# A change to a kernel

A Trainium2 kernel in Tile for eight cores. Each change is traced through the code before it is run; then its result is given, and at the end why.

## The inputs

From the reference program:

~~~python
kernel_name = 'mk_seq_preln_d1_jaxref_r8_93c2b7'
_drawn_inputs = setup_float32
def setup_float32(seed: int=0):
    np.random.seed(seed)
    _w = jnp.asarray
    def _L0_attn_setup():
        import jax, jax.numpy as jnp
        import numpy as np
        B, T, D = (2, 256, 128)
        H, DH = (16, 64)
        BASE = 10000.0
        def _rotate_half(u):
            u1, u2 = (u[..., :u.shape[-1] // 2], u[..., u.shape[-1] // 2:])
            return jnp.concatenate((-u2, u1), axis=-1)
        def _rope_cos_sin(seq_len, dim, dtype):
            inv_freq = 1.0 / BASE ** (jnp.arange(0, dim, 2, dtype=jnp.float32) / dim)
            t = jnp.arange(seq_len, dtype=jnp.float32)
            freqs = jnp.einsum('i,j->ij', t, inv_freq)
            emb = jnp.concatenate((freqs, freqs), axis=-1)
            return (emb.astype(dtype), jnp.cos(emb).astype(dtype), jnp.sin(emb).astype(dtype))
        key = jax.random.key(0)
        k1, k2, k3 = jax.random.split(key, 3)
        x = jax.random.normal(k1, (B, T, D), dtype=jnp.float32)
        qkv_w = jax.random.normal(k2, (3 * H * DH, D), dtype=jnp.float32) * np.sqrt(2.0 / (3 * H * DH))
        out_w = jax.random.normal(k3, (D, H * DH), dtype=jnp.float32) * np.sqrt(2.0 / D)
        return {'x': x, 'qkv_w': qkv_w, 'out_w': out_w}
    _L0_attn_in = _L0_attn_setup()
    def _L0_ffn_setup():
        import jax, jax.numpy as jnp
        import numpy as np
        CAPACITY_FACTOR = 1.25
        key = jax.random.key(0)
        ks = jax.random.split(key, 6)
        B, S, H, E = (4, 512, 128, 8)
        scale = 1.0 / np.sqrt(H)
        return {'tokens': jax.random.normal(ks[0], (B, S, H), dtype=jnp.float32), 'gate_w': jax.random.normal(ks[1], (E, H), dtype=jnp.float32) * scale, 'w1': jax.random.normal(ks[2], (E, H, H), dtype=jnp.float32) * scale, 'b1': jax.random.normal(ks[3], (E, H), dtype=jnp.float32) * 0.01, 'w2': jax.random.normal(ks[4], (E, H, H), dtype=jnp.float32) * scale, 'b2': jax.random.normal(ks[5], (E, H), dtype=jnp.float32) * 0.01}
    _L0_ffn_in = _L0_ffn_setup()
    _d = {'L0_attn_x': _L0_attn_in['x'], 'L0_attn_qkv_w': _L0_attn_in['qkv_w'], 'L0_attn_out_w': _L0_attn_in['out_w'], 'L0_ffn_gate_w': _L0_ffn_in['gate_w'], 'L0_ffn_w1': _L0_ffn_in['w1'], 'L0_ffn_b1': _L0_ffn_in['b1'], 'L0_ffn_w2': _L0_ffn_in['w2'], 'L0_ffn_b2': _L0_ffn_in['b2']}
    _x0 = _d['L0_attn_x']
    _d['L0_attn_x'] = jax.random.normal(jax.random.fold_in(jax.random.key(0), 1), (2, 1024, 128), dtype=_x0.dtype)
    del _x0
    return _d
def setup_float32(seed=0):
    import zlib
    import numpy as np
    out = dict(_drawn_inputs(seed))
    spreads = {}
    factors = {}
    for name, (base, spread) in spreads.items():
        noise = np.random.default_rng([zlib.crc32(name.encode()), seed]).standard_normal(out[name].shape)
        drawn = base * np.exp(spread * noise) if base else spread * noise
        out[name] = jnp.asarray(drawn.astype(out[name].dtype))
    for name, factor in factors.items():
        out[name] = (out[name] * factor).astype(out[name].dtype)
    return out
def setup_inputs():
    return {k: jnp.asarray(v).astype(jnp.bfloat16) for k, v in setup_float32(0).items()}
~~~

## The kernel

This version passes the check below. Parts that the changes do not touch are left out, as marked.

~~~python
import numpy as np
import ml_dtypes
import concourse.bass as bass
import concourse.tile as tile
from concourse import mybir
BF = mybir.dt.bfloat16
F32 = mybir.dt.float32
I32 = mybir.dt.int32
ALU = mybir.AluOpType
ACTF = mybir.ActivationFunctionType
AX = mybir.AxisListType
P = 128
T = 1024
CH = 512
NCH = 2
GROUPS = [list(range(8))]
ENG = {mybir.EngineType.PE, mybir.EngineType.Activation, mybir.EngineType.DVE, mybir.EngineType.SP}
TOP = 70.0
KNEE = 2.4
CAP = 320.0
CHUNKS = [(0, 512, 128), (512, 384, 96), (896, 128, 0)]
def input_shard_spec():
    return {
        "L0_attn_x": ("core_a", None, None),
        "L0_attn_out_w": (None, ("core_b", "hbm")),
    }
# ... lines 27 to 40 left out
def kernel(tc, ins, outs):
# ... lines 42 to 48 left out
    with tc.sbuf_pool(name="const", bufs=1) as cp, tc.sbuf_pool(name="work", bufs=1) as wp, \
            tc.psum_pool(name="ps", bufs=1) as pp:
        def big(name, dt=F32):
            return pp.tile([P, 2, CH] if dt == F32 else [P, 2048], dt, name=name, tag="S", bufs=2)
        def mid(name, dt=F32):
            return pp.tile([P, CH] if dt == F32 else [P, 1024], dt, name=name, tag="M", bufs=2)
        xr = cp.tile([P, 8, P], BF, name="xr")
        cs = cp.tile([P, NCH, 2, CH], BF, name="cs")
        ow = cp.tile([P, 256], BF, name="ow")
        gw = cp.tile([8, P], BF, name="gw")
# ... lines 59 to 63 left out
        wt = cp.tile([P, 3, 256], BF, name="wt")
# ... lines 65 to 73 left out
        for k, (q0, n, m) in enumerate(CHUNKS[:2]):
            t = cp.tile([m, P], BF, name=f"xo{k}")
# ... lines 76 to 78 left out
        idb = cp.tile([P, P], BF, name="idb")
        nc.gpsimd.memset(idb[:], 1.0)
        nc.gpsimd.affine_select(out=idb[:], in_=idb[:], pattern=[[1, P]], compare_op=ALU.is_equal, fill=0.0, base=0, channel_multiplier=-1)
        wz = cp.tile([P, CH], BF, name="wz")
        nc.vector.memset(wz[:].bitcast(F32), 0.0)
        epst = cp.tile([P, 1], F32, name="epst")
        nc.vector.memset(epst[:], 1e-5)
        idr = cp.tile([P, P], BF, name="idr")
        nc.gpsimd.memset(idr[:], 1.0)
        nc.gpsimd.affine_select(out=idr[:].rearrange("p (g u c) -> p g u c", u=2, c=16), in_=idr[:].rearrange("p (g u c) -> p g u c", u=2, c=16),
                                pattern=[[32, 4], [-16, 2], [1, 16]], compare_op=ALU.is_equal, fill=0.0, base=16, channel_multiplier=-1)
        idp = cp.tile([P, P], BF, name="idp")
        nc.gpsimd.memset(idp[:], 1.0)
        nc.gpsimd.affine_select(out=idp[:].rearrange("p (g t) -> p g t", g=4), in_=idp[:].rearrange("p (g t) -> p g t", g=4),
                                pattern=[[1, 4], [4, 32]], compare_op=ALU.is_equal, fill=0.0, base=0, channel_multiplier=-1)
        cen = cp.tile([P, P], BF, name="cen")
        nc.gpsimd.memset(cen[:], -1.0 / P)
        nc.gpsimd.affine_select(out=cen[:], in_=cen[:], pattern=[[1, P]], compare_op=ALU.not_equal, fill=1.0 - 1.0 / P, base=0, channel_multiplier=-1)
        msk = cp.tile([P, P], BF, name="msk")
        nc.gpsimd.memset(msk[:], 0.0)
        nc.gpsimd.affine_select(out=msk[:], in_=msk[:], pattern=[[1, P]], compare_op=ALU.is_ge, fill=-1.0e30, base=0, channel_multiplier=-1)
        wrm = big("wrm")
        for i in range(7):
            nc.tensor.matmul(wrm[:, 0], wz[:, 0:P], wz[:], start=True, stop=True)
        qz = [[cp.tile([P, 2, CH], BF, name=f"qz{p}{c}") for c in range(NCH)] for p in range(2)]
        for c in range(NCH):
            for p in range(2):
                e = nc.vector if c == 0 else nc.gpsimd
                e.memset(qz[p][c][64:128, 0, :].bitcast(F32), 0.0)
                e.memset(qz[p][c][0:64, 1, :].bitcast(F32), 0.0)
        kt = [[cp.tile([P, CH], BF, name=f"kt{p}{c}") for c in range(NCH)] for p in range(2)]
        va = [cp.tile([P, 4, 4, 65], BF, name=f"va{c}") for c in range(NCH)]
        ones = cp.tile([P, 2], BF, name="ones")
        kneem = cp.tile([P, P], BF, name="kneem")
        nc.gpsimd.memset(kneem[:], 4.0 / KNEE / TOP)
        rcs = cp.tile([P, 3, 16], F32, name="rcs")
        wT = cp.tile([P, 3, 256], BF, name="wT")
        wR = cp.tile([P, 2, 256], BF, name="wR")
        def weights_q():
            wps = big("wps", BF)
            for i in range(4):
                nc.tensor.transpose(wps[:, i * P:(i + 1) * P], wt[:, i // 2, (i % 2) * P:(i % 2 + 1) * P], idb[:])
            return wps
        def weights_r():
            wrp = big("wrp")
            for i in range(4):
                nc.tensor.matmul(wrp[:, 0, i * P:(i + 1) * P], wt[:, i // 2, (i % 2) * P:(i % 2 + 1) * P], idr[:], start=True, stop=True)
            return wrp
        fsc = cp.tile([P, 1], F32, name="fsc")
        def bound1():
            ps = [pp.tile([P, 2 * P], F32, name=f"gram{p}", tag="acc", bufs=2) for p in range(2)]
            for s in range(2):
                for h in range(2):
                    for p in range(2):
                        w = wt[64 * p:64 * p + 64, s, h * P:(h + 1) * P]
                        nc.tensor.matmul(ps[p][:, s * P:(s + 1) * P], w, w, start=(h == 0), stop=(h == 1), skip_group_check=True)
            return ps
        def bound2(ps):
            smb = wp.tile([P, 2], BF, name="sqb")
            for p in range(2):
                sq = wp.tile([P, 2 * P], BF, name=f"sq{p}")
                with nc.allow_low_precision(reason="a bound"):
                    nc.scalar.activation(sq[:], ps[p][:], ACTF.Square, accum_out=smb[:, p:p + 1])
            return smb
        def bound2b(smb):
            ps = mid("gram2")
            for p in range(2):
                nc.tensor.matmul(ps[:, 0:1], kneem[:], smb[:, p:p + 1], start=(p == 0), stop=(p == 1))
            return ps
        def bound3(ps):
            nc.vector.tensor_scalar(fsc[:], ps[:, 0:1], 8.0 * KNEE / TOP, 1.0, ALU.add, ALU.max)
            nc.vector.reciprocal(fsc[:], fsc[:])
        def bound4():
            nc.gpsimd.tensor_scalar(snd[2][:, 0, 72:73], fsc[:], 1.0, None, ALU.is_lt)
        def evac_q(wps):
            nc.scalar.copy(wT[:, 0:2].rearrange("d s (p h) -> d s h p", h=2), wps[:, 0:512].rearrange("d (s h p) -> d s h p", s=2, h=2))
        def evac_r(wrp):
            nc.scalar.copy(wR[:].rearrange("d s (p h) -> d s h p", h=2), wrp[:, 0].rearrange("d (s h p) -> d s h p", s=2, h=2))
        def weights_v():
            wps = mid("wpv", BF)
            for i in range(2):
                nc.tensor.transpose(wps[:, i * P:(i + 1) * P], wt[:, 2, i * P:(i + 1) * P], idb[:])
            nc.scalar.copy(wT[:, 2].rearrange("d (p h) -> d h p", h=2), wps[:, 0:256].rearrange("d (h p) -> d h p", h=2))
        xT = [cp.tile([P, CH], BF, name=f"xT{c}") for c in range(NCH)]
        st = [wp.tile([P, 4, 6], F32, name=f"st{c}") for c in range(NCH)]
        mv = [wp.tile([P, 4, 2], F32, name=f"mv{c}") for c in range(NCH)]
        rs = [wp.tile([P, 4], F32, name=f"rs{c}") for c in range(NCH)]
        xl = [wp.tile([P, 4, P], BF, name=f"xl{c}") for c in range(NCH)]
        def bn(c, ii):
            for i in ii:
                nc.vector.bn_stats(st[c][:, i], xr[:, 4 * c + i])
        def aggr(c):
            for i in range(4):
                nc.vector.bn_aggr(mv[c][:, i], st[c][:, i])
        def rstd(c):
            nc.scalar.activation(rs[c][:], mv[c][:, :, 1], ACTF.Ln, bias=epst[:])
            nc.scalar.activation(rs[c][:], rs[c][:], ACTF.Exp, scale=-0.5)
        def norm(c):
            for i in range(4):
                e = nc.vector if c == 0 else nc.gpsimd
                e.tensor_scalar(xl[c][:, i], xr[:, 4 * c + i], mv[c][:, i, 0:1], rs[c][:, i:i + 1], ALU.subtract, ALU.mult)
        def xtrans(c):
            tp = mid(f"tp{c}", BF) if c == 0 else pp.tile([P, CH], BF, name="tp1", tag="acc", bufs=2)
            for i in range(4):
                nc.tensor.transpose(tp[:, i * P:(i + 1) * P], xl[c][:, i], idb[:])
            if c == 0:
                nc.vector.tensor_copy(xT[c][:], tp[:, 0:CH])
            else:
                nc.vector.tensor_scalar(xT[c][:], tp[:, 0:CH], fsc[:], None, ALU.mult)
        def proj(c, p, s):
            m = wp.tile([P, 2, CH], BF, name=f"m{c}{p}{s}", tag="m", bufs=4)
            raw = c == 0 and (s == 0 or p == 1)
            if c == 0:
                ps = big(f"pj{c}{p}{s}")
                parts = [ps[:, 0], ps[:, 1]]
            else:
                parts = [mid(f"pj{c}{p}{s}{u}")[:] for u in range(2)]
            for u, w in enumerate((wT, wR)):
                nc.tensor.matmul(parts[u], w[:, s, p * P:(p + 1) * P], xT[c][:], start=True, stop=True)
            if raw:
                src = wp.tile([P, 2, CH], BF, name=f"raw{c}{p}{s}", tag="raw", bufs=3)
                if s == 0:
                    nc.scalar.mul(src[:], ps[:], fsc[:])
                else:
                    nc.scalar.copy(src[:], ps[:])
            def rest(e=nc.vector, mid=None):
                if c == 0:
                    nc.vector.tensor_tensor(m[:], (src if raw else ps)[:], cs[:, c], ALU.mult)
# ... lines 207 to 217 left out
        def vproj(c):
            nc.gpsimd.memset(va[c][:, :, :, 64:65], 1.0)
            o = va[c][:, :, :, 0:64]
            evac = nc.scalar.copy if c == 0 else nc.vector.tensor_copy
            rest = []
            for b in range(2):
                ps = pp.tile([P, 2, 256], F32, name=f"pv{c}{b}", tag="M", bufs=2)
                for i in range(2):
                    nc.tensor.matmul(ps[:, i], xT[c][:, (2 * b + i) * P:(2 * b + i + 1) * P], wT[:, 2], start=True, stop=True)
                rest.append(lambda b=b, ps=ps, evac=evac if b == 0 else nc.scalar.copy: evac(o[:, 2 * b:2 * b + 2], ps[:].rearrange("p i (h d) -> p i h d", h=4)))
            return rest
        OT = [[cp.tile([P, n], BF, name=f"OT{p}{k}") for k, (q0, n, m) in enumerate(CHUNKS)] for p in range(2)]
        def spread(ot, m):
            return ot.rearrange("e (g t) -> e t g", g=4 if m else 1)
        class Attend:
# ... lines 233 to 248 left out
            def step(self, js):
                n, nt, t0, c, off, nh, heads, hb, tg = self.n, self.nt, self.t0, self.c, self.off, self.nh, self.heads, self.hb, self.tg
                ps = big(f"s{tg}{js[0]}")
                pt = wp.tile([P, 2, CH], BF, name=f"p{tg}{js[0]}", tag="pt", bufs=10)
# ... lines 253 to 272 left out
                for d in diag:
                    dg = pt[:, :, d:d + P]
                    nc.gpsimd.affine_select(out=dg, in_=dg, pattern=[[0, 2], [1, P]], compare_op=ALU.is_ge,
                                            fill=0.0, base=0, channel_multiplier=-1)
            def av(self, js):
                nt, t0, heads, hb = self.nt, self.t0, self.heads, self.hb
                if self.accs is None:
                    self.accs = [pp.tile([P, hb, nt, 65], F32, name=f"acc{self.tg}{b}", tag="acc", bufs=2) for b in range(self.per)]
                blk = self.blk[js]
                for j in js:
                    for i in range(max(0, j - t0), nt):
                        for a, h in enumerate(heads):
                            nc.tensor.matmul(self.accs[a // hb][:, a % hb, i, :], blk[j, a, i], va[j // 4][:, j % 4, h, :],
                                             start=(j == 0 and i == 0 and a % hb == 0), stop=(j == t0 + i), skip_group_check=True)
            def steps(self):
                return [(self, js) for js in self.js]
            def fin(self):
                k, n, nt, nh, heads, hb, tg = self.k, self.n, self.nt, self.nh, self.heads, self.hb, self.tg
                o = wp.tile([P, nt, nh, 64], BF, name=f"o{tg}")
                for b, acc in enumerate(self.accs):
                    rc = rcs[:, k, (heads[0] + b * hb) * nt:(heads[0] + (b + 1) * hb) * nt].rearrange("p (h i) -> p h i", i=nt).unsqueeze(3)
                    nc.vector.reciprocal(rc, acc[:, :, :, 64:65])
                    nc.vector.tensor_tensor(o[:, :, b * hb:(b + 1) * hb, :].rearrange("p i h d -> p h i d"), acc[:, :, :, 0:64],
                                            rc.to_broadcast([P, hb, nt, 64]), ALU.mult)
                self.o = o
            def tr(self):
                k, n, nt, nh, heads, tg, o = self.k, self.n, self.nt, self.nh, self.heads, self.tg, self.o
                for pr in range(nh // 2):
                    p = heads[2 * pr] // 2
                    tp = mid(f"ot{tg}{pr}", BF)
                    for i in range(nt):
                        dst = tp[:, 0:P] if k == 2 else tp[:, 0:n].rearrange("e (g t) -> e g t", g=4)[:, :, i * 32:(i + 1) * 32]
                        nc.tensor.transpose(dst, o[:, i, 2 * pr:2 * pr + 2].rearrange("p h d -> p (h d)"), idb[:] if k == 2 else idp[:])
                    if k == 2 and pr == 1:
                        nc.scalar.copy(OT[p][k][:], tp[:, 0:n])
                    else:
                        nc.vector.tensor_copy(OT[p][k][:], tp[:, 0:n])
        every = []
        def exchange(dst, src, **pat):
            sem = cc.sems[every.index(dst)]
            inc = cc.remote_dma_broadcast_einops(dst[:], src, remote_sem=sem, **pat)
            cc.wait_inc(sem, inc, acquire=[dst[:]])
        SW = [72, 72, 74]
        snd = [cp.tile([m or P, 8 if m else 1, w], F32, name=f"snd{k}") for k, ((q0, n, m), w) in enumerate(zip(CHUNKS, SW))]
        rx = [cp.tile([m or P, 8, w], F32, name=f"rx{k}") for k, ((q0, n, m), w) in enumerate(zip(CHUNKS, SW))]
        xg = cp.tile([P, 2, 8], F32, name="xg")
        xgl = cp.tile([P, 2, 8], F32, name="xgl")
        def outproj(k):
            q0, n, m = CHUNKS[k]
            m_ = m or P
            if k == 1:
                pb = big("op1")
                ps = [pb[:, b, 0:272].rearrange("p (i d) -> p i d", d=136) for b in range(2)]
            else:
                ps = [pp.tile([P, 2, 136], F32, name=f"op{k}{b}", tag="M", bufs=2)[:] for b in range(2 if m else 1)]
            for i in range(4 if m else 1):
                o = ps[i // 2][0:m_, i % 2]
                for p in range(2):
                    lt = OT[p][k][:, i * m_:(i + 1) * m_]
                    nc.tensor.matmul(o[:, :], lt, oT[:, p, 0:136], start=(p == 0), stop=False, skip_group_check=True)
                    nc.tensor.matmul(o[:, 128:136], lt, oT[:, p, 136:144], start=False, stop=(p == 1), skip_group_check=True)
            if k == 1:
                v = pb[0:m, :, 0:272].rearrange("p b (i d) -> p b i d", d=136)
                o = snd[k][:, bass.ds(hs, 4)].rearrange("p (b i) w -> p b i w", b=2)
                nc.scalar.copy(o[:, :, :, 0:64].bitcast(BF), v[:, :, :, 0:128])
                nc.scalar.copy(o[:, :, :, 64:72], v[:, :, :, 128:136])
            elif m:
                for b in range(2):
                    e, h0 = nc.vector.tensor_copy, hv
                    e(snd[k][:, bass.ds(h0 + 2 * b, 2), 0:64].bitcast(BF), ps[b][0:m_, :, 0:128])
                    e(snd[k][:, bass.ds(h0 + 2 * b, 2), 64:72], ps[b][0:m_, :, 128:136])
            else:
                nc.scalar.copy(snd[k][:, 0, 0:64].bitcast(BF), ps[0][:, 0, 0:128])
                nc.scalar.copy(snd[k][:, 0, 64:72], ps[0][:, 0, 128:136])
                pat = dict(repeat="R P F -> S P R F")
                src = snd[k][:, 0]
            if m:
                pat = dict(rearrange="R P S F -> S P R F")
                src = snd[k][:]
            exchange(rx[k], src, **pat)
        x1 = [cp.tile([m, 64], F32, name=f"x1{k}") for k, (q0, n, m) in enumerate(CHUNKS[:2])]
        oh = cp.tile([P, 8], F32, name="oh")
        aoh = cp.tile([P, 8, 8], F32, name="aoh")
        allx = [cp.tile([m, 8, 64], F32, name=f"allx{k}") for k, (q0, n, m) in enumerate(CHUNKS[:2])]
        lgs = [cp.tile([m, 8], F32, name=f"lg{k}") for k, (q0, n, m) in enumerate(CHUNKS[:2])]
        def top2(dst, lg, tg, m):
            m8 = wp.tile([m, 8], F32, name=f"m8{tg}")
            nc.vector.max(m8[:], lg)
            nc.vector.tensor_scalar(dst, lg, m8[:, 1:2], None, ALU.is_ge)
        def finish_gate(k):
            q0, n, m = CHUNKS[k]
            lg = lgs[k]
            nc.vector.tensor_reduce(lg[:], rx[k][:, bass.ds(hv, 4), 64:72].rearrange("p r e -> p e r"), axis=AX.X, op=ALU.add)
            nc.vector.tensor_tensor(lg[:], lg[:], xg[0:m, k], ALU.add)
            top2(oh[0:m, 4 * k:4 * k + 4].bitcast(BF), lg[:], k, m)
            if k == 1:
                exchange(aoh, oh[:], repeat="R P F -> S P R F")
        def finish(k):
            q0, n, m = CHUNKS[k]
            xp = big(f"xp{k}")[:, 0]
            nc.tensor.matmul(xp[0:m, 0:P], idb[0:m, 0:m], xo[k][:], start=True, stop=False)
            for r in range(8):
                nc.tensor.matmul(xp[0:m, 0:P], idb[0:m, 0:m], rx[k][:, r, 0:64].bitcast(BF), start=False, stop=(r == 7))
            nc.scalar.copy(x1[k][:].bitcast(BF), xp[0:m, 0:P])
            exchange(allx[k], x1[k][:], repeat="R P F -> S P R F")
            for b in range(2):
                nc.sync.dma_start(out=out[b, q0:q0 + n].rearrange("(p g) d -> p g d", p=m), in_=allx[k][:, 4 * b:4 * b + 4].bitcast(BF))
        xl1 = cp.tile([P, 2, P], BF, name="xl1")
        ohl = cp.tile([P, 2, 8], BF, name="ohl")
        lgl = cp.tile([P, 2, 8], F32, name="lgl")
        tot = cp.tile([1, 8], F32, name="tot")
        def last_chunk(xl1, ohl, lgl):
            xp = mid("xpl")
            for b in range(2):
                nc.tensor.matmul(xp[:, b * P:(b + 1) * P], idb[:], xlast[:, 4 * b], start=True, stop=False)
                for r in range(4):
                    nc.tensor.matmul(xp[:, b * P:(b + 1) * P], idb[:], rx[2][:, 4 * b + r, 0:64].bitcast(BF), start=False, stop=(r == 3))
            nc.scalar.copy(xl1[:], xp[:, 0:256].rearrange("p (b d) -> p b d", b=2))
            nc.scalar.dma_start(out=out[:, 896:1024].rearrange("b p d -> p b d"), in_=xl1[:])
            nc.vector.tensor_reduce(lgl[:], rx[2][:, :, 64:72].rearrange("p (b r) e -> p b e r", r=4), axis=AX.X, op=ALU.add)
            nc.vector.tensor_tensor(lgl[:], lgl[:], xgl[:], ALU.add)
            for b in range(2):
                top2(ohl[:, b], lgl[:, b], f"l{b}", P)
        def count(tot):
            cps = pp.tile([1, P], F32, name="cps", tag="acc", bufs=2)
            nc.tensor.matmul(cps[:], ones[:, 0:1], aoh[:].bitcast(BF), start=True, stop=False, skip_group_check=True)
            nc.tensor.matmul(cps[:, 0:32], ones[:, 1:2], rx[2][:, :, 72:74].bitcast(BF), start=False, stop=False, skip_group_check=True)
            nc.tensor.matmul(cps[:, 0:16], ones[:, 0:1], ohl[:].rearrange("p b e -> p (b e)"), start=False, stop=True, skip_group_check=True)
            nc.vector.tensor_reduce(tot[:], cps[:].rearrange("p (r e) -> p e r", e=8), axis=AX.X, op=ALU.add)
        gT = cp.tile([P, 2, 8], BF, name="gT")
        oT = cp.tile([P, 2, 144], BF, name="oT")
        xlast = cp.tile([P, 8, P], BF, name="xlast")
        gt0 = cp.tile([P, 8], BF, name="gt0")
        xoT = cp.tile([P, 224], BF, name="xoT")
        xlT = cp.tile([P, 256], BF, name="xlT")
        def small_consts():
            nc.gpsimd.memset(ones[:, 0:1], 1.0)
            nc.gpsimd.memset(ones[:, 1:2], -1.0e6)
            for k in range(2):
                nc.gpsimd.memset(snd[k][:], 0.0)
            nc.gpsimd.memset(snd[2][:, 0, 73:74], 0.0)
            nc.gpsimd.memset(oh[:], 0.0)
        def small(name, dt=F32):
            return pp.tile([P, CH], dt, name=name, tag="acc", bufs=2)
        def gate1():
            ps = pp.tile([P, 1024], BF, name="g1", tag="acc", bufs=2)
            for i in range(2):
                nc.tensor.transpose(ps[:, i * P:(i + 1) * P], ow[:, i * P:(i + 1) * P], idb[:])
            nc.tensor.transpose(ps[:, 512:520], gw[:], idb[0:8, 0:8])
            nc.scalar.copy(gt0[:], ps[:, 512:520])
            nc.scalar.copy(oT[:, :, 0:128], ps[:, 0:256].rearrange("p (a b) -> p a b", b=P))
        def hilo(dst_hi, dst_lo, ps):
            nc.vector.tensor_copy(dst_hi, ps)
            nc.vector.tensor_tensor(dst_lo, ps, dst_hi, ALU.subtract)
        def gate2():
            ps = small("g2")
            nc.tensor.matmul(ps[:, 0:8], cen[:], gt0[:], start=True, stop=True)
            hilo(gT[:, 0], gT[:, 1], ps[:, 0:8])
        def gate3():
            ps = small("g3")
            for p in range(2):
                for i in range(2):
                    nc.tensor.matmul(ps[:, p * 8:p * 8 + 8], ow[:, p * P:(p + 1) * P], gT[:, i], start=(i == 0), stop=(i == 1))
            v = ps[:, 0:16].rearrange("p (a b) -> p a b", b=8)
            hilo(oT[:, :, 128:136], oT[:, :, 136:144], v)
        def xo1():
            ps = pp.tile([P, 1024], BF, name="xo1", tag="acc", bufs=2)
            for k in range(2):
                m = CHUNKS[k][2]
                nc.tensor.transpose(ps[:, k * P:k * P + m], xo[k][:], idb[0:m, 0:m])
            nc.vector.tensor_copy(xoT[:], ps[:, 0:224])
        def xo2():
            ps = small("xo2")
            for k in range(2):
                m = CHUNKS[k][2]
                for i in range(2):
                    nc.tensor.matmul(ps[0:m, k * 8:k * 8 + 8], xoT[:, k * P:k * P + m], gT[:, i], start=(i == 0), stop=(i == 1))
            for k in range(2):
                m = CHUNKS[k][2]
                nc.vector.tensor_copy(xg[0:m, k], ps[0:m, k * 8:k * 8 + 8])
        def xl1_():
            ps = pp.tile([P, 1024], BF, name="xl1p", tag="acc", bufs=2)
            for b in range(2):
                nc.tensor.transpose(ps[:, b * P:(b + 1) * P], xlast[:, 4 * b], idb[:])
            nc.vector.tensor_copy(xlT[:], ps[:, 0:256])
        def xl2_():
            ps = small("xl2p")
            for b in range(2):
                for i in range(2):
                    nc.tensor.matmul(ps[:, b * 8:b * 8 + 8], xlT[:, b * P:(b + 1) * P], gT[:, i], start=(i == 0), stop=(i == 1))
            nc.vector.tensor_copy(xgl[:], ps[:, 0:16].rearrange("p (a b) -> p a b", b=8))
        A = {(k, h): Attend(k, [h, h + 1]) for k in (0, 1) for h in (0, 2)}
        A[2] = Attend(2, [0, 1, 2, 3])
        G = [g for a in A.values() for g in a.steps()]
# ... lines 467 to 471 left out
        def S(*gs):
            for g in gs:
                G[g][0].step(G[g][1])
        def V(*gs):
            for g in gs:
                G[g][0].av(G[g][1])
                if g in fins:
                    fins[g].fin()
        every += rx + allx + [aoh, xlast]
        with tc.collective(replica_groups=GROUPS, shared_outs=[t[:] for t in every], sems=len(every)) as cc:
            with tc.manual_schedule(engines=ENG):
# ... lines 483 to 535 left out
                q11 = proj(1, 1, 0)
                q11(nc.gpsimd)
                S(9)
                V(4)
                S(10)
                k11 = proj(1, 1, 1)
                k11(nc.gpsimd)
                S(11)
                V(5)
# ... lines 545 to 568 left out
                A[1, 2].tr()
                outproj(0)
                outproj(1)
                V(18, 19, 20)
                xo1()
                V(21)
                xl1_()
                A[2].tr()
                outproj(2)
                xo2()
                xl2_()
                finish_gate(0)
                finish(0)
                finish_gate(1)
                finish(1)
            last_chunk(xl1, ohl, lgl)
            count(tot)
        tmn = wp.tile([1, 2], F32, name="tmn")
        nc.vector.tensor_reduce(tmn[:, 0:1], tot[:], axis=AX.X, op=ALU.min)
        nc.vector.tensor_scalar(tmn[:, 1:2], tmn[:, 0:1], CAP + 0.5, None, ALU.is_lt)
        redo = cp.tile([1, 1], I32, name="redo")
        nc.vector.scalar_tensor_tensor(redo[:], tmn[:, 0:1], -1.0e5, tmn[:, 1:2], ALU.is_lt, ALU.add)
        tc.no_sync_barrier()
        rv = nc.values_load(redo[0:1, 0:1], min_val=0, max_val=2)
        with tc.If(rv > 0, preferred_fallthrough_block=False):
            with tc.If(rv > 1):
                with tc.sbuf_pool(name="slowa", bufs=1) as sp:
                    zero = sp.tile([P, 2], F32, name="zero")
                    isc = sp.tile([P, 1], F32, name="isc")
                    ivs = sp.tile([P, 1], F32, name="ivs")
                    nc.vector.reciprocal(ivs[:], fsc[:])
                    nc.vector.tensor_scalar(isc[:], ivs[:], 0.125, None, ALU.mult)
                    for p in range(2):
                        nc.vector.tensor_scalar(kt[p][1][:], kt[p][1][:], ivs[:], None, ALU.mult)
                    nc.vector.tensor_scalar(va[1][:, :, :, 0:64], va[1][:, :, :, 0:64], ivs[:], None, ALU.mult)
                    nc.vector.memset(zero[:], 0.0)
                    qa = sp.tile([P, 2, 8, 2, P], BF, name="qa")
                    ka = sp.tile([P, 2 * T], BF, name="ka")
                    vb = sp.tile([P, 4, 8, 65], BF, name="vb")
                    oa = sp.tile([P, 2 * T], BF, name="oa")
                    wm = sp.tile([P, T + 7 * P], BF, name="wm")
                    nc.gpsimd.memset(wm[:], 0.0)
                    nc.gpsimd.affine_select(out=wm[:], in_=wm[:], pattern=[[-1, T + 7 * P]], compare_op=ALU.is_ge, fill=-1.0e30, base=7 * P, channel_multiplier=1)
                    for c in range(NCH):
                        nc.gpsimd.tensor_copy(vb[:, :, 4 * c:4 * c + 4].rearrange("p h j d -> p j h d"), va[c][:])
                        for p in range(2):
                            nc.gpsimd.tensor_copy(ka[:, p * T + c * CH:p * T + (c + 1) * CH], kt[p][c][:])
                            nc.gpsimd.tensor_copy(qa[:, p, 4 * c:4 * c + 4].rearrange("p i a q -> p a i q"), qz[p][c][:].rearrange("p a (i q) -> p a i q", q=P))
                    qf, vf = qa[:].rearrange("p g i a q -> p (g i a q)"), vb[:].rearrange("p h j d -> p (h j d)")
                    with tc.For_i(0, 2, 1) as ip, tc.For_i(0, 8, 1) as ii:
                        so = sp.tile([P, 2, 64], BF, name="so")
                        for a in range(2):
                            ps = big(f"ss{a}")
                            psf = ps[:].rearrange("p a b -> p (a b)")
                            for u in range(2):
                                nc.tensor.matmul(ps[:, u], qf[:, bass.ds(ip * (16 * P) + ii * (2 * P) + a * P, P)], ka[:, bass.ds(ip * T + u * CH, CH)],
                                                 start=True, stop=False, skip_group_check=True)
                                nc.tensor.matmul(ps[:, u], idb[:], wm[:, bass.ds(ii * -P + (7 * P + u * CH), CH)], start=False, stop=True, skip_group_check=True)
                            mx = sp.tile([P, 1], F32, name=f"mx{a}")
                            nc.vector.reduce_max(mx[:], psf, axis=AX.X)
                            nc.vector.tensor_scalar(mx[:], mx[:], isc[:], -1.0, ALU.mult, ALU.mult)
                            sx = sp.tile([P, T], BF, name=f"sx{a}")
                            nc.scalar.activation(sx[:], psf, ACTF.Exp, scale=isc[:], bias=mx[:])
# ... lines 632 to 634 left out
                            sxt = sp.tile([P, T], BF, name=f"sxt{a}")
                            nc.vector.tensor_copy(sxt[:], tp[:])
                            acc = pp.tile([P, 65], F32, name=f"sa{a}", tag="acc", bufs=2)
                            for j in range(8):
                                nc.tensor.matmul(acc[:], sxt[:, j * P:(j + 1) * P], vf[:, bass.ds(ip * 1040 + (a * 520 + j * 65), 65)], start=(j == 0), stop=(j == 7))
                            rc = sp.tile([P, 1], F32, name=f"sr{a}")
                            nc.vector.reciprocal(rc[:], acc[:, 64:65])
                            nc.vector.tensor_scalar(so[:, a], acc[:, 0:64], rc[:], None, ALU.mult)
                        tp = mid("sot", BF)
                        nc.tensor.transpose(tp[:, 0:P], so[:].rearrange("p h d -> p (h d)"), idb[:])
                        nc.vector.tensor_copy(oa[:, bass.ds(ip * T + ii * P, P)], tp[:, 0:P])
                    for p in range(2):
                        for k, (q0, n, m) in enumerate(CHUNKS):
                            nc.gpsimd.tensor_copy(spread(OT[p][k][:], m), oa[:, p * T + q0:p * T + q0 + n].rearrange("e (t g) -> e t g", g=4 if m else 1))
                    nc.vector.tensor_copy(snd[2][:, 0, 72:74], zero[:])
                    with tc.collective(replica_groups=GROUPS, shared_outs=[t[:] for t in every[:6]], sems=6) as cc:
                        for k in range(2):
                            outproj(k)
                            finish_gate(k)
                            finish(k)
                        outproj(2)
                        last_chunk(xl1, ohl, lgl)
                        count(tot)
            with tc.sbuf_pool(name="slowf", bufs=1) as sp:
                w1 = sp.tile([P, 8, P], BF, name="w1")
                w2 = sp.tile([P, 8, P], BF, name="w2")
                b1r = sp.tile([8, P], BF, name="b1r")
                b2r = sp.tile([1, 8, P], BF, name="b2r")
                nc.sync.dma_start(out=w1[:], in_=ins["L0_ffn_w1"].rearrange("e f h -> f e h"))
                nc.sync.dma_start(out=w2[:], in_=ins["L0_ffn_w2"].rearrange("e f h -> f e h"))
                nc.scalar.dma_start(out=b1r[:], in_=ins["L0_ffn_b1"][:, :])
                nc.scalar.dma_start(out=b2r[:].rearrange("o e d -> o (e d)"), in_=ins["L0_ffn_b2"].rearrange("e d -> (e d)").unsqueeze(0))
                one = sp.tile([1, P], BF, name="one")
                nc.vector.memset(one[:], 1.0)
                kp = sp.tile([1, 8], BF, name="kp")
                nc.vector.tensor_scalar(kp[:], tot[:], CAP + 0.5, None, ALU.is_lt)
                kps = mid("kps")
                nc.tensor.matmul(kps[:, 0:8], one[:], kp[:], start=True, stop=True)
                keep = sp.tile([P, 8], F32, name="keep")
                nc.vector.tensor_copy(keep[:], kps[:, 0:8])
                bp = mid("bp", BF)
                nc.tensor.transpose(bp[:, 0:8], b1r[:], idb[0:8, 0:8])
                b1 = sp.tile([P, 8], F32, name="b1")
                nc.vector.tensor_copy(b1[:], bp[:, 0:8])
                toks = [(CHUNKS[k][2], x1[k][:].bitcast(BF), lgs[k][:]) for k in range(2)]
                toks += [(P, xl1[:, b], lgl[:, b]) for b in range(2)]
                fT = sp.tile([P, 4, P], BF, name="fT")
                nc.vector.memset(fT[:], 0.0)
                wts, accs = [], []
                for t, (m, xv, lg) in enumerate(toks):
                    fs = sp.tile([m, 6], F32, name=f"fs{t}")
                    fm = sp.tile([m, 2], F32, name=f"fm{t}")
                    fr = sp.tile([m, 1], F32, name=f"fr{t}")
# ... lines 688 to 691 left out
                    fx = sp.tile([m, P], BF, name=f"fx{t}")
                    nc.vector.tensor_scalar(fx[:], xv, fm[:, 0:1], fr[:], ALU.subtract, ALU.mult)
                    fp_ = mid(f"fp{t}", BF)
                    nc.tensor.transpose(fp_[:, 0:m], fx[:], idb[0:m, 0:m])
                    nc.vector.tensor_copy(fT[:, t, 0:m], fp_[:, 0:m])
                    m8 = sp.tile([m, 8], F32, name=f"fm8{t}")
                    nc.vector.max(m8[:], lg)
                    sel = sp.tile([m, 8], F32, name=f"fsel{t}")
                    nc.vector.tensor_scalar(sel[:], lg, m8[:, 1:2], None, ALU.is_ge)
                    e8 = sp.tile([m, 8], F32, name=f"fe8{t}")
                    nc.vector.tensor_scalar(e8[:], lg, m8[:, 0:1], fr[:], ALU.subtract, ALU.mult)
                    nc.scalar.activation(e8[:], e8[:], ACTF.Exp)
                    sm = sp.tile([m, 1], F32, name=f"fsm{t}")
# ... lines 705 to 710 left out
                    ac = sp.tile([m, P], F32, name=f"fac{t}")
# ... lines 712 to 714 left out
                with tc.For_i(0, 8, 1) as e:
# ... lines 716 to 718 left out
                    wTe = sp.tile([P, 2, P], BF, name="wTe")
# ... lines 720 to 722 left out
                    z = sp.tile([P, CH], F32, name="fz")
                    u = sp.tile([P, CH], F32, name="fu")
# ... lines 725 to 729 left out
                    hT = sp.tile([P, 4, P], BF, name="fhT")
                    nc.vector.tensor_tensor(hT[:].rearrange("p t m -> p (t m)"), z[:], u[:], ALU.mult)
                    yp = pp.tile([P, 4, P], F32, name="fy", tag="acc", bufs=2)
# ... lines 733 to 736 left out
                fo = [sp.tile([m, 64], F32, name=f"fo{t}") for t, (m, xv, lg) in enumerate(toks)]
# ... lines 738 to 741 left out
                fall = [sp.tile([CHUNKS[k][2], 8, 64], F32, name=f"fall{k}") for k in range(2)]
# ... lines 743 to 751 left out
~~~

## The check

Each version is built for the chip and then run in the instruction-level simulator with its race detector on. The run must end, and the outputs must be finite and agree with the reference within bounds. A version can fail by a data race, a semaphore race, a deadlock, NaN or inf, wrong values, a read of memory that it has not written, or a refusal by the build. The simulator fills memory that was never written with NaN and refuses most reads of bytes that still belong to an earlier tile. Tile gives a tile its slot at its first write; tiles of one tag take their slots in the order in which the code first writes them, while other ready work may be reordered; a deadlock over slots is found when the kernel is built.

## Change 1, to the kernel above

~~~diff
--- before.py
+++ after.py
@@ -125,6 +125,7 @@
                 nc.tensor.matmul(wrp[:, 0, i * P:(i + 1) * P], wt[:, i // 2, (i % 2) * P:(i % 2 + 1) * P], idr[:], start=True, stop=True)
             return wrp
         fsc = cp.tile([P, 1], F32, name="fsc")
+        ref = cp.tile([P, 1], F32, name="ref")
         def bound1():
             ps = [pp.tile([P, 2 * P], F32, name=f"gram{p}", tag="acc", bufs=2) for p in range(2)]
             for s in range(2):
@@ -149,7 +150,7 @@
             nc.vector.tensor_scalar(fsc[:], ps[:, 0:1], 8.0 * KNEE / TOP, 1.0, ALU.add, ALU.max)
             nc.vector.reciprocal(fsc[:], fsc[:])
         def bound4():
-            nc.gpsimd.tensor_scalar(snd[2][:, 0, 72:73], fsc[:], 1.0, None, ALU.is_lt)
+            nc.gpsimd.tensor_scalar(ref[:], fsc[:], 1.0, -1.0e6, ALU.is_lt, ALU.mult)
         def evac_q(wps):
             nc.scalar.copy(wT[:, 0:2].rearrange("d s (p h) -> d s h p", h=2), wps[:, 0:512].rearrange("d (s h p) -> d s h p", s=2, h=2))
         def evac_r(wrp):
@@ -312,7 +313,7 @@
             sem = cc.sems[every.index(dst)]
             inc = cc.remote_dma_broadcast_einops(dst[:], src, remote_sem=sem, **pat)
             cc.wait_inc(sem, inc, acquire=[dst[:]])
-        SW = [72, 72, 74]
+        SW = [72, 72, 72]
         snd = [cp.tile([m or P, 8 if m else 1, w], F32, name=f"snd{k}") for k, ((q0, n, m), w) in enumerate(zip(CHUNKS, SW))]
         rx = [cp.tile([m or P, 8, w], F32, name=f"rx{k}") for k, ((q0, n, m), w) in enumerate(zip(CHUNKS, SW))]
         xg = cp.tile([P, 2, 8], F32, name="xg")
@@ -355,16 +356,16 @@
         aoh = cp.tile([P, 8, 8], F32, name="aoh")
         allx = [cp.tile([m, 8, 64], F32, name=f"allx{k}") for k, (q0, n, m) in enumerate(CHUNKS[:2])]
         lgs = [cp.tile([m, 8], F32, name=f"lg{k}") for k, (q0, n, m) in enumerate(CHUNKS[:2])]
-        def top2(dst, lg, tg, m):
+        def top2(dst, lg, tg, m, *less):
             m8 = wp.tile([m, 8], F32, name=f"m8{tg}")
             nc.vector.max(m8[:], lg)
-            nc.vector.tensor_scalar(dst, lg, m8[:, 1:2], None, ALU.is_ge)
+            nc.vector.tensor_scalar(dst, lg, m8[:, 1:2], *(less or [None]), ALU.is_ge, *([ALU.add] if less else []))
         def finish_gate(k):
             q0, n, m = CHUNKS[k]
             lg = lgs[k]
             nc.vector.tensor_reduce(lg[:], rx[k][:, bass.ds(hv, 4), 64:72].rearrange("p r e -> p e r"), axis=AX.X, op=ALU.add)
             nc.vector.tensor_tensor(lg[:], lg[:], xg[0:m, k], ALU.add)
-            top2(oh[0:m, 4 * k:4 * k + 4].bitcast(BF), lg[:], k, m)
+            top2(oh[0:m, 4 * k:4 * k + 4].bitcast(BF), lg[:], k, m, ref[0:m])
             if k == 1:
                 exchange(aoh, oh[:], repeat="R P F -> S P R F")
         def finish(k):
@@ -375,8 +376,9 @@
                 nc.tensor.matmul(xp[0:m, 0:P], idb[0:m, 0:m], rx[k][:, r, 0:64].bitcast(BF), start=False, stop=(r == 7))
             nc.scalar.copy(x1[k][:].bitcast(BF), xp[0:m, 0:P])
             exchange(allx[k], x1[k][:], repeat="R P F -> S P R F")
-            for b in range(2):
-                nc.sync.dma_start(out=out[b, q0:q0 + n].rearrange("(p g) d -> p g d", p=m), in_=allx[k][:, 4 * b:4 * b + 4].bitcast(BF))
+        def store(k, b, e=nc.sync):
+            q0, n, m = CHUNKS[k]
+            e.dma_start(out=out[b, q0:q0 + n].rearrange("(p g) d -> p g d", p=m), in_=allx[k][:, 4 * b:4 * b + 4].bitcast(BF))
         xl1 = cp.tile([P, 2, P], BF, name="xl1")
         ohl = cp.tile([P, 2, 8], BF, name="ohl")
         lgl = cp.tile([P, 2, 8], F32, name="lgl")
@@ -387,18 +389,22 @@
                 nc.tensor.matmul(xp[:, b * P:(b + 1) * P], idb[:], xlast[:, 4 * b], start=True, stop=False)
                 for r in range(4):
                     nc.tensor.matmul(xp[:, b * P:(b + 1) * P], idb[:], rx[2][:, 4 * b + r, 0:64].bitcast(BF), start=False, stop=(r == 3))
+            cps = count_early()
             nc.scalar.copy(xl1[:], xp[:, 0:256].rearrange("p (b d) -> p b d", b=2))
             nc.scalar.dma_start(out=out[:, 896:1024].rearrange("b p d -> p b d"), in_=xl1[:])
             nc.vector.tensor_reduce(lgl[:], rx[2][:, :, 64:72].rearrange("p (b r) e -> p b e r", r=4), axis=AX.X, op=ALU.add)
             nc.vector.tensor_tensor(lgl[:], lgl[:], xgl[:], ALU.add)
             for b in range(2):
                 top2(ohl[:, b], lgl[:, b], f"l{b}", P)
-        def count(tot):
-            cps = pp.tile([1, P], F32, name="cps", tag="acc", bufs=2)
-            nc.tensor.matmul(cps[:], ones[:, 0:1], aoh[:].bitcast(BF), start=True, stop=False, skip_group_check=True)
-            nc.tensor.matmul(cps[:, 0:32], ones[:, 1:2], rx[2][:, :, 72:74].bitcast(BF), start=False, stop=False, skip_group_check=True)
-            nc.tensor.matmul(cps[:, 0:16], ones[:, 0:1], ohl[:].rearrange("p b e -> p (b e)"), start=False, stop=True, skip_group_check=True)
-            nc.vector.tensor_reduce(tot[:], cps[:].rearrange("p (r e) -> p e r", e=8), axis=AX.X, op=ALU.add)
+            return cps
+        def count_early():
+            cps = pp.tile([1, 8], F32, name="cps", tag="acc", bufs=2)
+            for i in range(16):
+                nc.tensor.matmul(cps[:], ones[:, 0:1], aoh[:, i // 2, 4 * (i % 2):4 * (i % 2) + 4].bitcast(BF), start=(i == 0), stop=False, skip_group_check=True)
+            return cps
+        def count(cps):
+            for b in range(2):
+                nc.tensor.matmul(cps[:], ones[:, 0:1], ohl[:, b], start=False, stop=(b == 1), skip_group_check=True)
         gT = cp.tile([P, 2, 8], BF, name="gT")
         oT = cp.tile([P, 2, 144], BF, name="oT")
         xlast = cp.tile([P, 8, P], BF, name="xlast")
@@ -406,11 +412,9 @@
         xoT = cp.tile([P, 224], BF, name="xoT")
         xlT = cp.tile([P, 256], BF, name="xlT")
         def small_consts():
-            nc.gpsimd.memset(ones[:, 0:1], 1.0)
-            nc.gpsimd.memset(ones[:, 1:2], -1.0e6)
+            nc.gpsimd.memset(ones[:], 1.0)
             for k in range(2):
                 nc.gpsimd.memset(snd[k][:], 0.0)
-            nc.gpsimd.memset(snd[2][:, 0, 73:74], 0.0)
             nc.gpsimd.memset(oh[:], 0.0)
         def small(name, dt=F32):
             return pp.tile([P, CH], dt, name=name, tag="acc", bufs=2)
@@ -442,7 +446,7 @@
                 nc.tensor.transpose(ps[:, k * P:k * P + m], xo[k][:], idb[0:m, 0:m])
             nc.vector.tensor_copy(xoT[:], ps[:, 0:224])
         def xo2():
-            ps = small("xo2")
+            ps = big("xo2")[:, 0]
             for k in range(2):
                 m = CHUNKS[k][2]
                 for i in range(2):
@@ -451,7 +455,7 @@
                 m = CHUNKS[k][2]
                 nc.vector.tensor_copy(xg[0:m, k], ps[0:m, k * 8:k * 8 + 8])
         def xl1_():
-            ps = pp.tile([P, 1024], BF, name="xl1p", tag="acc", bufs=2)
+            ps = big("xl1p", BF)
             for b in range(2):
                 nc.tensor.transpose(ps[:, b * P:(b + 1) * P], xlast[:, 4 * b], idb[:])
             nc.vector.tensor_copy(xlT[:], ps[:, 0:256])
@@ -570,30 +574,33 @@
                 outproj(0)
                 outproj(1)
                 V(18, 19, 20)
+                V(21)
                 xo1()
-                V(21)
                 xl1_()
                 A[2].tr()
-                outproj(2)
                 xo2()
                 xl2_()
+                outproj(2)
                 finish_gate(0)
                 finish(0)
                 finish_gate(1)
                 finish(1)
-            last_chunk(xl1, ohl, lgl)
-            count(tot)
-        tmn = wp.tile([1, 2], F32, name="tmn")
-        nc.vector.tensor_reduce(tmn[:, 0:1], tot[:], axis=AX.X, op=ALU.min)
-        nc.vector.tensor_scalar(tmn[:, 1:2], tmn[:, 0:1], CAP + 0.5, None, ALU.is_lt)
+                store(0, 0)
+                store(0, 1)
+                store(1, 0)
+            cps = last_chunk(xl1, ohl, lgl)
+            count(cps)
+            store(1, 1, nc.scalar)
+        tmn = wp.tile([1, 1], F32, name="tmn")
+        nc.vector.tensor_reduce(tmn[:], cps[:], axis=AX.X, op=ALU.min)
         redo = cp.tile([1, 1], I32, name="redo")
-        nc.vector.scalar_tensor_tensor(redo[:], tmn[:, 0:1], -1.0e5, tmn[:, 1:2], ALU.is_lt, ALU.add)
+        nc.vector.tensor_scalar(redo[:], tmn[:], -1.0, 4096.0, ALU.mult, ALU.add)
+        nc.vector.tensor_copy(tot[:], cps[:])
         tc.no_sync_barrier()
-        rv = nc.values_load(redo[0:1, 0:1], min_val=0, max_val=2)
-        with tc.If(rv > 0, preferred_fallthrough_block=False):
-            with tc.If(rv > 1):
+        rv = nc.values_load(redo[0:1, 0:1], min_val=0, max_val=2**31 - 1)
+        with tc.If(rv > int(4095 - CAP), preferred_fallthrough_block=False):
+            with tc.If(rv > 4096):
                 with tc.sbuf_pool(name="slowa", bufs=1) as sp:
-                    zero = sp.tile([P, 2], F32, name="zero")
                     isc = sp.tile([P, 1], F32, name="isc")
                     ivs = sp.tile([P, 1], F32, name="ivs")
                     nc.vector.reciprocal(ivs[:], fsc[:])
@@ -601,7 +608,6 @@
                     for p in range(2):
                         nc.vector.tensor_scalar(kt[p][1][:], kt[p][1][:], ivs[:], None, ALU.mult)
                     nc.vector.tensor_scalar(va[1][:, :, :, 0:64], va[1][:, :, :, 0:64], ivs[:], None, ALU.mult)
-                    nc.vector.memset(zero[:], 0.0)
                     qa = sp.tile([P, 2, 8, 2, P], BF, name="qa")
                     ka = sp.tile([P, 2 * T], BF, name="ka")
                     vb = sp.tile([P, 4, 8, 65], BF, name="vb")
@@ -646,15 +652,18 @@
                     for p in range(2):
                         for k, (q0, n, m) in enumerate(CHUNKS):
                             nc.gpsimd.tensor_copy(spread(OT[p][k][:], m), oa[:, p * T + q0:p * T + q0 + n].rearrange("e (t g) -> e t g", g=4 if m else 1))
-                    nc.vector.tensor_copy(snd[2][:, 0, 72:74], zero[:])
+                    nc.vector.memset(ref[:], 0.0)
                     with tc.collective(replica_groups=GROUPS, shared_outs=[t[:] for t in every[:6]], sems=6) as cc:
                         for k in range(2):
                             outproj(k)
                             finish_gate(k)
                             finish(k)
+                            for b in range(2):
+                                store(k, b)
                         outproj(2)
-                        last_chunk(xl1, ohl, lgl)
-                        count(tot)
+                        cps = last_chunk(xl1, ohl, lgl)
+                        count(cps)
+                        nc.vector.tensor_copy(tot[:], cps[:])
             with tc.sbuf_pool(name="slowf", bufs=1) as sp:
                 w1 = sp.tile([P, 8, P], BF, name="w1")
                 w2 = sp.tile([P, 8, P], BF, name="w2")
~~~

### Trace

1. Hunks in order.
   - `ref`, a new [P,1] F32 tile in `cp`.
   - `bound4` writes `ref` on Pool instead of `snd[2][:, 0, 72:73]`.
   - `SW[2]` goes 74→72, which narrows `snd[2]` and `rx[2]`.
   - `top2` takes an optional second scalar; `finish_gate` passes `ref[0:m]`.
   - The output DMAs leave `finish` for `store`.
   - `last_chunk` calls `count_early` (16 matmuls, `cps` [1,8], tag acc) and returns `cps`; `count` adds two matmuls.
   - `ones` becomes all 1.0; the memset of `snd[2]` column 73 goes.
   - `xo2` and `xl1_` move from tag acc to tag S.
   - The tail reorders `V(21)`, `xo1`, `outproj(2)` and the stores.
   - `redo` becomes `4096 - min`, with new thresholds.
   - The slow path loses `zero`, clears `ref`, and calls `store`.

2. `ref`: is it written before its first read? The writer is `nc.gpsimd.tensor_scalar(ref[:], fsc[:], 1.0, -1.0e6, ALU.is_lt, ALU.mult)`. Both operands are SBUF, so Pool may touch them. The readers are DVE in `finish_gate`. Tile places the semaphore between the two. The call of `bound4` lies in lines left out, but its definition is the only place where the old column 72 was filled, and the whole of `snd[2][:, 0]`'s 74 columns used to be sent. The value is -1e6, or 0 times -1e6, which is -0.0; 1 + -0.0 = 1, so an unflagged run keeps its one-hot.

3. `top2` argument expansion. With `less = (ref[0:m],)` the call is `tensor_scalar(dst, lg, m8[:,1:2], ref[0:m], is_ge, add)`, the same positional form as `norm`'s `mv, rs, subtract, mult`. With no `less` it is `m8, None, is_ge`, as before. The Trainium skill on VectorE says two [P,1] scalars must share a dtype: both are F32. For k=1, m=96 and `ref[0:96]` matches `lg` and `oh[0:96]`. All of these operands start at partition 0, so the different-quadrant hang has no case. The bf16 destination rounds -1e6 slightly, which is harmless for a sign test.

4. Is any byte of the narrowed `snd[2]` unwritten when sent? `outproj(2)` writes columns 0:64 and 64:72 of `snd[k][:, 0]`; width 72 is covered exactly. `rx[2]` is read at 0:64 and 64:72 only. The old read of 72:74 is removed with the old `count`. Space shrinks by 72 bytes there, while `ref` adds one small tile.

5. `count_early`, run by hand. `oh` is [P,8] F32, that is 16 bf16: words 0:4 hold chunk 0's eight experts, words 4:8 chunk 1's. i=0 reads `aoh[:, 0, 0:4]`, i=1 `aoh[:, 0, 4:8]`, i=7 `aoh[:, 3, 4:8]`, i=15 `aoh[:, 7, 4:8]`. Each bitcasts to [P,8] bf16 against `ones[:, 0:1]`, giving [1,8]. Rows 96..127 of chunk 1 are zero from `memset(oh[:], 0.0)`. Tokens: 8·(128+96) + 256 = 2048, so the column totals sum to 4096 as they should for top 2.

6. Does the open `cps` group lose its bits? `start` is set only at i=0; the two `ohl` matmuls have `start=False`. The Trainium skill's PSUM page says a first matmul clears bits over its own bank and quadrants only. `cps` owns an acc bank, while `xpl` with its `start=True` for b=0 and b=1 lies in an M bank. Two live tiles do not share a bank. The columns accumulate.

7. Waits for `aoh`: `exchange(aoh, ...)` ends with `cc.wait_inc(sem, inc, acquire=[dst[:]])`, and the PE reads come later in program order, so the acquire covers them. No core's `aoh` send depends on another core's `last_chunk`; it depends on `rx[0]` and `rx[1]`, sent by `outproj(0)` and `outproj(1)`. No cross-core cycle appears.

8. Tag S slots in the tail. First writes run op1, xl1p, xo2, xp0, xp1. xl1p needs the tile before op1 freed: a score tile whose reader precedes. xo2 needs op1 freed, by ACT's two copies in `outproj(1)`, earlier in ACT order. xp0 needs xl1p freed by DVE's `xlT` copy; xp1 needs xo2 freed by the two `xg` copies. Each releasing instruction stands earlier in code than the waiting one. `big("xo2")[:, 0]` is [P,512] F32, one bank; `big("xl1p", BF)` is [P,2048], and 0:256 is used.

9. Tag acc. A[2]'s accumulator is followed by xo1, xl2p, cps. `V(21)` now ends A[2] before xo1; `fin` on DVE frees its slot before xl2p needs one. cps needs xo1's slot, freed by the `xoT` copy. `cps` is then held until `tensor_copy(tot[:], cps[:])`, ahead of the branches, so the slow paths' acc tiles do not meet it. In the inner branch the second `cps` is copied to `tot` before `fy`.

10. `outproj(2)` after `xl2_`: its M tile op20 follows ot tiles whose DVE and ACT copies come earlier. The DVE order xo2, xl2 before `finish_gate(0)` supplies `xg` before its read; `xgl` is written before `last_chunk`. No wait vanishes with the move.

11. Stores. `store(0,0)`, `store(0,1)`, `store(1,0)` go on SP after both finishes, `store(1,1, nc.scalar)` on ACT inside the collective. All read `allx`, acquired by its `wait_inc`. Could a skipped half of `out` remain? k=0 and k=1 times b=0 and b=1 gives four calls, all present; 896:1024 is stored in `last_chunk`. An ACT DMA is plain HWDGE without a cast. The slow path repeats all four.

12. Thresholds. `redo = 4096 - min`, exact in fp32 and written to I32. The outer branch: 4096 - min > int(4095 - 320.0) = 3775 means min < 321, the same as min < 320.5 for integers. The inner one: > 4096 means min < 0. One flagged rank contributes about -999424·224; eight of them about -1.79e9, below 2^31. Since every core sums the same `aoh`, the inner branch is uniform. The bound `2**31 - 1` is wide, yet a normal value lies within 0..4096.

13. `tot`: previously written in `count`; now by `tensor_copy` on both paths before `slowf` reads it for `kp`. DVE reads one PSUM input per instruction. `nc.vector.memset(ref[:], 0.0)` precedes the slow `finish_gate`, so the recount carries no penalty and `tot` becomes true counts.

14. Weighing. No step produced a fault. The riskiest new access is PE's early read of `aoh` and the `cps` group held open across `last_chunk`; `cc.wait_inc(sem, inc, acquire=[dst[:]])` and the separate acc bank close it. The remaining doubt is the wide `values_load` range and the lines left out. The forecast is a pass.

Verdict before the run: it passes the check (chance of passing: 83 in 100).

### Result

The version passed the check.

## Why change 1 passed

A near version deadlocked:

~~~text
concourse.bass_interp.DeadlockException: Deadlock detected!
Tile sa0_1028 (needed by I-952, BassTileConditionalBlock from kernel.py::602) is waiting for a slot of tag 'acc' of pool 'ps' (bufs=2); only 1 of that tag's slots is held (by cps_901), but this control-flow block can't start until as many are free as its body uses.
If the tiles on a line above must be live at the same time, raise bufs= for their tag or give some of them another tag.
Core 0, ins I-1223, BassTilePoolBoundary (alloc boundary of pool slowf) from kernel.py::667 deadlocked waiting for instruction I-1222, BassTilePoolBoundary (release boundary of pool slowa) from kernel.py::603 to complete in instruction I-1223
[cut]
~~~

From that version to this one:

~~~diff
--- before.py
+++ after.py
@@ -596,8 +596,8 @@
         redo = cp.tile([1, 1], I32, name="redo")
         nc.vector.tensor_scalar(redo[:], tmn[:], -1.0, 4096.0, ALU.mult, ALU.add)
+        nc.vector.tensor_copy(tot[:], cps[:])
         tc.no_sync_barrier()
         rv = nc.values_load(redo[0:1, 0:1], min_val=0, max_val=2**31 - 1)
         with tc.If(rv > int(4095 - CAP), preferred_fallthrough_block=False):
-            nc.vector.tensor_copy(tot[:], cps[:])
             with tc.If(rv > 4096):
                 with tc.sbuf_pool(name="slowa", bufs=1) as sp:
~~~

It could most easily have broken over the two slots of tag `acc`. `count_early` allocates `cps` with `tag="acc", bufs=2`, and `last_chunk` returns it, so the tile outlives `count` and is read at the kernel's tail. The slow attention body allocates `sa0` and `sa1` under the same tag, so it wants both slots.

What keeps it right is `nc.vector.tensor_copy(tot[:], cps[:])`, placed before `tc.no_sync_barrier()`. It is the last read of that `cps`. The slot is therefore free before either `tc.If`, and later code reads the SBUF tile `tot`.

The near version placed that copy inside the outer `tc.If`. Its message says `sa0_1028`, needed by the `BassTileConditionalBlock`, waits for a slot of `acc` while `cps_901` holds one, and that the block "can't start until as many are free as its body uses". That rule comes from the message. The copy there still stood ahead of `with tc.If(rv > 4096):`; likely the slot's release was tied to the enclosing outer block, which the message does not print. The kernel before the change reduced `cps` into `tot` inside `count`, ahead of the branches, which protected it in the same way.

On a chip. No chip run of this version is shown, and a pass in the simulator leaves that open.

The trace in hindsight. The forecast was right, and step 9 decided it: `cps` is held only until the copy "ahead of the branches".

Step 2 is false in "the only place where the old column 72 was filled": the removed slow-path copy of `zero` into `snd[2][:, 0, 72:74]` filled it too.

Step 12 is false in "exact in fp32" for flagged runs: one rank's 999424·224 = 223,870,976 exceeds 2^24, so low bits of the counts can be lost; only the sign test matters there.

Step 14 ranked the early `aoh` read and the `cps` group held open across `last_chunk` as riskiest; the near run points instead to the `acc` slot still held at the branches. Steps 2, 8 and 9 lean on left-out lines for the `bound4` call, the score readers and the number of A[2] accumulators. The pass settles the build's slot doubts; the flagged branch's values are not run as far as printed.

To carry over. When a PSUM tile is kept alive up to a Tile conditional, check that its last read stands before the outermost If whenever the body needs every slot of that tile's tag.
